# A change to a kernel

A Trainium2 kernel in Tile for eight cores. Each change is traced through the code before it is run; then its result is given, and at the end why.

## The inputs

From the reference program:

~~~python
kernel_name = 'mk_adj_preln_d4_adj_r2_d3ea9e'
~~~

The reference program's inputs, by name, type and shape, before any split over the cores:

~~~text
x: bfloat16 [8, 1024, 256]
adj: bfloat16 [8, 1024, 1024]
L0_gnn_Wq_w: bfloat16 [256, 256]
L0_gnn_Wq_b: bfloat16 [256]
L0_gnn_Wk_w: bfloat16 [256, 256]
L0_gnn_Wk_b: bfloat16 [256]
L0_gnn_Wv_w: bfloat16 [256, 256]
L0_gnn_Wv_b: bfloat16 [256]
L1_gnn_w: bfloat16 [256, 256]
L2_gnn_W: bfloat16 [256, 512]
L3_gnn_Wv: bfloat16 [256, 256]
L3_gnn_bv: bfloat16 [256]
L3_gnn_aw: bfloat16 [512, 1]
L3_gnn_ab: bfloat16 [1]
L3_gnn_Wk: bfloat16 [3, 256, 256]
L3_gnn_bk: bfloat16 [3, 256]
~~~

## The kernel

This version passes the check below.

~~~python
from concourse import mybir
from concourse.masks import make_identity
from concourse.libnrt import (
    PhysicalAddress,
    get_dma_mask_from_physical,
    logical_to_physical_core_id,
)
BF = mybir.dt.bfloat16
F32 = mybir.dt.float32
ALU = mybir.AluOpType
ACT = mybir.ActivationFunctionType
P = 128
NC = 8
D = 256
LN_EPS = 1e-5
SHARD = ("core_a", "core_b", "hbm")
def input_shard_spec():
    return {"x": (SHARD, None, None), "adj": (SHARD, None, None)}
def kernel(tc, ins, outs):
    nc = tc.nc
    out = outs[0]
    x, adj = ins["x"], ins["adj"]
    with (
        tc.sbuf_pool(name="sb", bufs=1) as sb,
        tc.sbuf_pool(name="wk", bufs=3) as wk,
        tc.psum_pool(name="ps", bufs=1) as ps,
        nc.allow_low_precision("bf16 matmul operands"),
        nc.allow_non_contiguous_dma("bias columns"),
    ):
        def mmtile(name):
            return ps.tile([P, 512], F32, name=name, tag="mm", bufs=4)
        def mmtile_bf(name):
            return ps.tile([P, 1024], BF, name=name, tag="mm", bufs=4)
        def acctile(name, w=512):
            return ps.tile([P, w], F32, name=name, tag="acc", bufs=4)
        V, S, G, T, SY = nc.vector, nc.scalar, nc.gpsimd, nc.tensor, nc.sync
        S.preload_act_table_set("natural_log_exp_and_others")
        order = tc.manual_schedule()
        order.__enter__()
        xin = [sb.tile([P, 2, D], BF, name=f"xin{g}") for g in range(4)]
        xr = x[0].rearrange("(c p) d -> p c d", p=P)
        wq = sb.tile([P, 2, D], BF, name="wq")
        wkk = sb.tile([P, 2, D], BF, name="wkk")
        bkc = sb.tile([P, 2], BF, name="bkc")
        bqc = sb.tile([P, 2], BF, name="bqc")
        adjn = [[sb.tile([P, 4, D], BF, name=f"adjn{half}{q}") for q in range(4)] for half in range(2)]
        wv = sb.tile([P, 2, D], BF, name="wv")
        bvb = sb.tile([P, D], BF, name="bvb")
        def load_adj(half, q):
            SY.dma_start(out=adjn[half][q][:], in_=adj[0, half * 512:(half + 1) * 512, q * D:(q + 1) * D].rearrange("(k p) m -> p k m", p=P))
        S.dma_start(out=wq[:], in_=ins["L0_gnn_Wq_w"][:].rearrange("(o p) d -> p o d", p=P))
        S.dma_start(out=bqc[:], in_=ins["L0_gnn_Wq_b"][:].rearrange("(o p) -> p o", p=P))
        S.dma_start(out=bkc[:], in_=ins["L0_gnn_Wk_b"][:].rearrange("(o p) -> p o", p=P))
        for g in range(4):
            SY.dma_start(out=xin[g][:], in_=xr[:, 2 * g:2 * g + 2, :])
            if g == 1:
                SY.dma_start(out=wkk[:], in_=ins["L0_gnn_Wk_w"][:].rearrange("(o p) d -> p o d", p=P))
        load_adj(0, 0)
        load_adj(0, 1)
        SY.dma_start(out=wv[:], in_=ins["L0_gnn_Wv_w"][:].rearrange("(o p) d -> p o d", p=P))
        load_adj(0, 2)
        load_adj(0, 3)
        SY.dma_start(out=bvb[:], in_=ins["L0_gnn_Wv_b"][:].unsqueeze(0).to_broadcast([P, D]))
        for q in range(4):
            load_adj(1, q)
        ident = sb.tile([P, P], BF, name="ident")
        make_identity(nc, ident[:])
        w1 = sb.tile([P, 2, D], BF, name="w1")
        SY.dma_start(out=w1[:], in_=ins["L1_gnn_w"][:].rearrange("(f p) o -> p f o", p=P))
        w2 = sb.tile([P, 2, 512], BF, name="w2")
        SY.dma_start(out=w2[:], in_=ins["L2_gnn_W"][:].rearrange("(o p) f -> p o f", p=P))
        wk3 = sb.tile([P, 3, 2, D], BF, name="wk3")
        SY.dma_start(out=wk3[:].rearrange("p k f o -> p (k f) o"), in_=ins["L3_gnn_Wk"][:].rearrange("k (f p) o -> p (k f) o", p=P))
        u = sb.tile([P, 2, 2], F32, name="u")
        ub = sb.tile([P, 2], F32, name="ub")
        ubs = sb.tile([P, 2], F32, name="ubs")
        ush = sb.tile([P, 2, 3], BF, name="ush")
        u2b = sb.tile([P, 2, P], BF, name="u2b")
        bks = sb.tile([P, D], F32, name="bks")
        wv3 = sb.tile([P, 2, D], BF, name="wv3")
        awb = sb.tile([P, 512], BF, name="awb")
        bv3b = sb.tile([P, D], BF, name="bv3b")
        abb = sb.tile([P, 1], BF, name="abb")
        bk3 = sb.tile([P, 3, D], BF, name="bk3")
        G.dma_start(out=wv3[:], in_=ins["L3_gnn_Wv"][:].rearrange("(f p) o -> p f o", p=P))
        G.dma_start(out=awb[:], in_=ins["L3_gnn_aw"][:, :].rearrange("a b -> b a").to_broadcast([P, 512]))
        G.dma_start(out=bv3b[:], in_=ins["L3_gnn_bv"][:].unsqueeze(0).to_broadcast([P, D]))
        G.dma_start(out=abb[:], in_=ins["L3_gnn_ab"][:].unsqueeze(0).to_broadcast([P, 1]))
        for k in range(3):
            G.dma_start(out=bk3[:, k], in_=ins["L3_gnn_bk"][k:k + 1].to_broadcast([P, D]))
        epsc = sb.tile([P, 1], F32, name="epsc")
        V.memset(epsc[:], LN_EPS)
        ones = sb.tile([P, P], BF, name="ones")
        V.memset(ones[:], 1.0)
        vaug = sb.tile([P, NC, 257], BF, name="vaug")
        V.memset(vaug[:, :, 256:257], 1.0)
        g2 = sb.tile([P, NC, 257], BF, name="g2")
        V.memset(g2[:, :, 256:257], 1.0)
        wtile = sb.tile([P, 512], BF, name="wtile")
        V.memset(wtile[:], 1.0)
        def stats(xa, c0, tag):
            st = wk.tile([P, 2, 6], F32, name=f"st{tag}", tag="st")
            mv = wk.tile([P, 2, 2], F32, name=f"mv{tag}", tag="mv")
            for k in range(2):
                V.bn_stats(out=st[:, k, :], in_=xa[:, c0 + k, :])
            for k in range(2):
                V.bn_aggr(out=mv[:, k, :], in_=st[:, k, :])
            return mv
        def rsqrt(mv, tag):
            rstd = wk.tile([P, 2], F32, name=f"rstd{tag}", tag="rstd")
            lnv = wk.tile([P, 2], F32, name=f"lnv{tag}", tag="lnv")
            S.activation(out=lnv[:], in_=mv[:, :, 1], func=ACT.Ln, bias=epsc[:], scale=1.0)
            S.activation(out=rstd[:], in_=lnv[:], func=ACT.Exp, scale=-0.5)
            return rstd
        def norm(xa, c0, h, tag, dve=False, alldve=False):
            mv = stats(xa, c0, tag)
            yield
            if alldve:
                rstd = rsqrt(mv, tag)
                yield
                for k in range(2):
                    V.tensor_scalar(out=h[:, c0 + k, :], in0=xa[:, c0 + k, :], scalar1=mv[:, k, 0:1], scalar2=rstd[:, k:k + 1], op0=ALU.subtract, op1=ALU.mult)
                yield
                return
            nm = wk.tile([P, 2], F32, name=f"nm{tag}", tag="nm")
            G.tensor_scalar(out=nm[:], in0=mv[:, :, 0], scalar1=-1.0, scalar2=None, op0=ALU.mult)
            rstd = rsqrt(mv, tag)
            nmr = wk.tile([P, 2], F32, name=f"nmr{tag}", tag="nmr")
            G.tensor_tensor(out=nmr[:], in0=nm[:], in1=rstd[:], op=ALU.mult)
            yield
            if dve:
                V.tensor_scalar(out=h[:, c0 + 1, :], in0=xa[:, c0 + 1, :], scalar1=mv[:, 1, 0:1], scalar2=rstd[:, 1:2], op0=ALU.subtract, op1=ALU.mult)
            for k in range(1 if dve else 2):
                S.activation(out=h[:, c0 + k, :], in_=xa[:, c0 + k, :], func=ACT.Relu, bias=nmr[:, k:k + 1], scale=rstd[:, k:k + 1])
            yield
        h0 = sb.tile([P, NC, D], BF, name="h0", tag="h", bufs=2)
        h0T = [sb.tile([P, 2, 512], BF, name=f"h0T{g}", tag=f"hT{g}", bufs=2) for g in range(2)]
        def norm0(c0, late=False):
            g, b = c0 // 2, 0
            mv = stats(xin[g], b, f"a{c0}")
            if late:
                yield
            rstd = rsqrt(mv, f"a{c0}")
            yield
            yield [V.tensor_scalar(out=h0[:, c0 + k, :], in0=xin[g][:, b + k, :], scalar1=mv[:, k, 0:1], scalar2=rstd[:, k:k + 1], op0=ALU.subtract, op1=ALU.mult) for k in range(2)]
        def tr(h, c0, n, name):
            pt = mmtile_bf(name)
            for d in range(2):
                for k in range(n):
                    T.transpose(out=pt[:, (d * n + k) * P:(d * n + k + 1) * P], in_=h[:, c0 + k, d * P:(d + 1) * P], identity=ident[:])
            return pt[:, 0:2 * n * P].rearrange("p (d n) -> p d n", d=2)
        mt = sb.tile([P, 2, D], BF, name="mt")
        qk = sb.tile([P, 2], BF, name="qk")
        wvt = sb.tile([P, 2, D], BF, name="wvt")
        kb = sb.tile([P, 2], F32, name="kb")
        kpT = sb.tile([P, 2, 1024], BF, name="kpT")
        tk = sb.tile([P, NC], F32, name="tk")
        x0b = sb.tile([P, NC, D], F32, name="x0b", tag="xa")
        x1 = sb.tile([P, NC, D], F32, name="x1", tag="xb")
        h1 = sb.tile([P, NC, D], BF, name="h1", tag="h", bufs=2)
        adjT = [[sb.tile([P, 2, 512], BF, name=f"adjT{half}_{q}") for q in range(4)] for half in range(2)]
        def aT(mc, half):
            return adjT[half][mc // 2][:, mc % 2, :]
        def tr_adj(half, q, eng, acc=False):
            pa = ps.tile([P, 1024], BF, name=f"pa{half}{q}", tag="acc", bufs=4) if acc else mmtile_bf(f"pa{half}{q}")
            for m in range(2):
                for k in range(4):
                    T.transpose(out=pa[:, m * 512 + k * P:m * 512 + (k + 1) * P], in_=adjn[half][q][:, k, m * P:(m + 1) * P], identity=ident[:])
            src = pa[:].rearrange("p (m n) -> p m n", m=2)
            if eng == "later":
                return lambda: S.copy(out=adjT[half][q][:], in_=src)
            if eng == "v":
                V.tensor_copy(out=adjT[half][q][:], in_=src)
            else:
                S.copy(out=adjT[half][q][:], in_=src)
        def kprime(half, eng, between=None):
            pkp = {}
            for i in range(2):
                pkp[i] = mmtile(f"pkp{half}{i}")
            for d in range(2):
                for i in range(2):
                    T.matmul(pkp[i][:], lhsT=mt[:, d, i * P:(i + 1) * P], rhs=h0T[half][:, d, :], start=(d == 0), stop=(d == 1))
            if between:
                between()
            for i in range(2):
                dst = kpT[:, i, half * 512:(half + 1) * 512]
                if eng[i] == "v":
                    V.tensor_scalar(out=dst, in0=pkp[i][:], scalar1=kb[:, i:i + 1], scalar2=None, op0=ALU.add)
                else:
                    S.activation(out=dst, in_=pkp[i][:], func=ACT.Identity, bias=kb[:, i:i + 1], scale=1.0)
        def keybias(half):
            pq = mmtile(f"pq{half}")
            for c in range(4):
                for d in range(2):
                    cc = half * 4 + c
                    T.matmul(pq[:, c:c + 1], lhsT=h0T[half][:, d, c * P:(c + 1) * P], rhs=qk[:, d:d + 1], start=(d == 0), stop=(d == 1))
            V.tensor_copy(out=tk[:, half * 4:half * 4 + 4], in_=pq[:, 0:4])
        def values(pr, eng):
            pv = mmtile(f"pv{pr}")
            for k in range(2):
                c = 2 * pr + k
                for d in range(2):
                    T.matmul(pv[:, k * 256:(k + 1) * 256], lhsT=h0T[c // 4][:, d, (c % 4) * P:(c % 4 + 1) * P], rhs=wvt[:, d, :], start=(d == 0), stop=(d == 1))
            src = pv[:].rearrange("p (c d) -> p c d", c=2)
            if eng == "v":
                V.tensor_copy(out=vaug[:, 2 * pr:2 * pr + 2, 0:256], in_=src)
            else:
                S.copy(out=vaug[:, 2 * pr:2 * pr + 2, 0:256], in_=src)
        deg = sb.tile([P, NC], F32, name="deg")
        part = [sb.tile([P, 4, D], F32, name=f"dsum{g}") for g in range(2)]
        def deg_g(half):
            a = adjn[half]
            G.tensor_tensor(out=part[half][:], in0=a[0][:], in1=a[1][:], op=ALU.add)
            for q in (2, 3):
                G.tensor_tensor(out=part[half][:], in0=part[half][:], in1=a[q][:], op=ALU.add)
        rdeg = sb.tile([P, NC], F32, name="rdeg")
        rdb = sb.tile([P, 1024], F32, name="rdb")
        dg = [sb.tile([P, P], BF, name=f"dg{c}") for c in range(NC)]
        prd = {}
        def degs(half):
            sl = slice(4 * half, 4 * half + 4)
            V.tensor_reduce(out=deg[:, sl], in_=part[half][:], op=ALU.add, axis=mybir.AxisListType.X)
            V.tensor_scalar(out=rdeg[:, sl], in0=deg[:, sl], scalar1=1e-6, scalar2=None, op0=ALU.max)
            V.reciprocal(out=rdeg[:, sl], in_=rdeg[:, sl])
        def diag(c, eng):
            if eng == "g":
                G.tensor_scalar(out=dg[c][:], in0=ident[:], scalar1=rdeg[:, c:c + 1], scalar2=None, op0=ALU.mult)
            else:
                S.activation(out=dg[c][:], in_=ident[:], func=ACT.Copy, scale=rdeg[:, c:c + 1])
        def degb_mm(half):
            prd[half] = mmtile(f"prd{half}")
            for k in range(4):
                T.matmul(prd[half][:, k * P:(k + 1) * P], lhsT=ones[:], rhs=dg[4 * half + k][:], start=True, stop=True)
        def degb_ev(half):
            V.tensor_copy(out=rdb[:, half * 512:(half + 1) * 512], in_=prd[half][:])
        wT = {}
        po = {}
        def score(half, k, late=False):
            pst = mmtile(f"ps{half}{k}")
            for d in range(2):
                T.matmul(pst[:], lhsT=kpT[:, d, k * P:(k + 1) * P], rhs=h0T[half][:, d, :], start=(d == 0), stop=(d == 1))
            ex = wk.tile([P, 512], BF, name=f"ex{half}{k}", tag="ex")
            S.activation(out=ex[:], in_=pst[:], func=ACT.Exp, bias=tk[:, k:k + 1], scale=1.0)
            def weigh():
                w = wk.tile([P, 512], BF, name=f"w{half}{k}", tag="w", bufs=6)
                V.tensor_tensor(out=w[:], in0=ex[:], in1=aT(k, half), op=ALU.mult)
                wT[half, k] = w
            return weigh if late else weigh()
        def pv_mm(half, i, k):
            if (half, i) not in po:
                po[half, i] = acctile(f"po{half}{i}", 257)
            T.matmul(po[half, i][:], lhsT=wT[half, k][:, i * P:(i + 1) * P], rhs=vaug[:, k, :], start=(k == 0), stop=(k == NC - 1))
        def pv(half, k):
            for i in range(4):
                pv_mm(half, i, k)
        rs0 = {}
        def epi0a(half, i):
            c = half * 4 + i
            rs0[c] = wk.tile([P, 1], F32, name=f"rs{c}", tag="rs", bufs=4)
            V.reciprocal(out=rs0[c][:], in_=po[half, i][:, 256:257])
        def epi0b(half, i):
            c = half * 4 + i
            V.scalar_tensor_tensor(out=x1[:, c, :], in0=po[half, i][:, 0:256], scalar=rs0[c][:], in1=x0b[:, c, :], op0=ALU.mult, op1=ALU.add)
        upr = [sb.tile([P, D], BF, name=f"upr{i}") for i in range(6)]
        def uprod(i):
            src, a = ((wv3[:, 0, :], wv3[:, 1, :], bv3b[:])[i // 2], i % 2)
            dst = ub[:, a:a + 1] if i >= 4 else u[:, i // 2, a:a + 1]
            V.scalar_tensor_tensor(out=upr[i][:], in0=src, scalar=1.0, in1=awb[:, a * 256:(a + 1) * 256], op0=ALU.mult, op1=ALU.mult, accum_out=dst)
        def ufin():
            V.tensor_tensor(out=ub[:, 1:2], in0=ub[:, 1:2], in1=abb[:], op=ALU.add)
            V.tensor_copy(out=ush[:, :, 0], in_=u[:, :, 0])
            V.tensor_tensor(out=ub[:, 1:2], in0=ub[:, 1:2], in1=ub[:, 0:1], op=ALU.add)
            V.tensor_scalar(out=ush[:, :, 1], in0=u[:, :, 0], scalar1=0.2, scalar2=None, op0=ALU.mult)
            V.tensor_scalar(out=ush[:, :, 2], in0=u[:, :, 1], scalar1=-0.2, scalar2=None, op0=ALU.mult)
            V.tensor_scalar(out=ubs[:, 0:1], in0=ub[:, 1:2], scalar1=0.8, scalar2=None, op0=ALU.mult)
            V.tensor_scalar(out=ubs[:, 1:2], in0=ub[:, 1:2], scalar1=-0.2, scalar2=-27.631021, op0=ALU.mult, op1=ALU.add)
            for f in range(2):
                V.tensor_scalar(out=u2b[:, f, :], in0=ones[:], scalar1=u[:, f, 1:2], scalar2=None, op0=ALU.mult)
        def h0_tr(half):
            pts = [ps.tile([P, 1024], BF, name=f"pt{half}{d}", tag="acc", bufs=4) for d in range(2)]
            for d in range(2):
                for k in range(4):
                    T.transpose(out=pts[d][:, k * P:(k + 1) * P], in_=h0[:, 4 * half + k, d * P:(d + 1) * P], identity=ident[:])
            V.tensor_scalar(out=h0T[half][:, 0, :], in0=pts[0][:, 0:512], scalar1=0.0, scalar2=None, op0=ALU.max)
            S.activation(out=h0T[half][:, 1, :], in_=pts[1][:, 0:512], func=ACT.Relu)
        n0, n2 = norm0(0), norm0(2)
        next(n0)
        next(n2)
        warm = mmtile("warm")
        for i in range(7):
            T.matmul(warm[:], lhsT=ones[:], rhs=wtile[:], start=True, stop=True)
        for i in range(2):
            pm = mmtile(f"pm{i}")
            for o in range(2):
                T.matmul(pm[:, 0:256], lhsT=wkk[:, o, i * P:(i + 1) * P], rhs=wq[:, o, :], start=(o == 0), stop=(o == 1))
            S.copy(out=mt[:, i, :], in_=pm[:, 0:256])
        pk = mmtile("pk")
        def biascols():
            for i in range(2):
                for o in range(2):
                    T.matmul(pk[:, i:i + 1], lhsT=wq[:, o, i * P:(i + 1) * P], rhs=bkc[:, o:o + 1], start=(o == 0), stop=(o == 1))
                for o in range(2):
                    T.matmul(pk[:, 2 + i:3 + i], lhsT=wkk[:, o, i * P:(i + 1) * P], rhs=bqc[:, o:o + 1], start=(o == 0), stop=(o == 1))
            S.copy(out=kb[:], in_=pk[:, 0:2])
            S.copy(out=qk[:], in_=pk[:, 2:4])
        next(n0)
        next(n2)
        h0_tr(0)
        n4 = norm0(4)
        next(n4)
        n6 = norm0(6, late=True)
        next(n6)
        biascols()
        kprime(0, "sv")
        ta = tr_adj(0, 0, "later", acc=True)
        keybias(0)
        next(n6)
        ta()
        next(n4)
        next(n6)
        tr_adj(0, 1, "v", acc=True)
        w00 = score(0, 0, late=True)
        w01 = score(0, 1, late=True)
        pvw = mmtile_bf("pvw")
        for o in range(2):
            for d in range(2):
                T.transpose(out=pvw[:, d * 256 + o * P:d * 256 + (o + 1) * P], in_=wv[:, o, d * P:(d + 1) * P], identity=ident[:])
        V.tensor_copy(out=wvt[:], in_=pvw[:, 0:512].rearrange("p (d o) -> p d o", d=2))
        h0_tr(1)
        w00()
        w01()
        score(0, 2)
        for c in range(NC):
            G.tensor_tensor(out=x0b[:, c, :], in0=xin[c // 2][:, c % 2, :], in1=bvb[:], op=ALU.add)
        G.tensor_tensor(out=bks[:], in0=bk3[:, 0, :], in1=bk3[:, 1, :], op=ALU.add)
        G.tensor_tensor(out=bks[:], in0=bks[:], in1=bk3[:, 2, :], op=ALU.add)
        values(0, "v")
        tr_adj(0, 2, "s", acc=True)
        kprime(1, "vs")
        values(1, "v")
        score(0, 3)
        deg_g(0)
        deg_g(1)
        pv(0, 0)
        keybias(1)
        tr_adj(0, 3, "v")
        pv(0, 1)
        score(0, 4)
        values(2, "v")
        pv(0, 2)
        score(0, 5)
        uprod(0)
        uprod(1)
        pv(0, 3)
        values(3, "s")
        score(0, 6)
        uprod(2)
        uprod(3)
        pv(0, 4)
        score(0, 7)
        uprod(4)
        uprod(5)
        tr_adj(1, 0, "s")
        score(1, 0)
        def last(half):
            for i in range(4):
                for k in range(5, NC):
                    pv_mm(half, i, k)
                epi0a(half, i)
                if i:
                    epi0b(half, i - 1)
                if half and i == 2:
                    next(nb4)
            epi0b(half, 3)
        last(0)
        tr_adj(1, 1, "s")
        score(1, 1)
        score(1, 2)
        tr_adj(1, 2, "v")
        pv(1, 0)
        nb0 = norm(x1, 0, h1, "b0")
        nb2 = norm(x1, 2, h1, "b2")
        nb4 = norm(x1, 4, h1, "b4")
        nb6 = norm(x1, 6, h1, "b6")
        next(nb0)
        score(1, 3)
        pv(1, 1)
        next(nb0)
        tr_adj(1, 3, "v")
        score(1, 4)
        pv(1, 2)
        next(nb2)
        score(1, 5)
        pv(1, 3)
        score(1, 6)
        score(1, 7)
        pv(1, 4)
        next(nb2)
        next(nb0)
        next(nb2)
        w2t = sb.tile([P, 4, D], BF, name="w2t")
        pw2 = mmtile_bf("pw2")
        for f in range(4):
            for o in range(2):
                T.transpose(out=pw2[:, f * 256 + o * P:f * 256 + (o + 1) * P], in_=w2[:, o, f * P:(f + 1) * P], identity=ident[:])
        last(1)
        next(nb4)
        next(nb6)
        next(nb4)
        next(nb6)
        next(nb6)
        S.copy(out=w2t[:], in_=pw2[:].rearrange("p (f o) -> p f o", f=4))
        def agg(acc, h, half, mcs):
            for mc in mcs:
                for f in range(2):
                    T.matmul(acc[half][f][:], lhsT=h[:, mc, f * P:(f + 1) * P], rhs=aT(mc, half), start=(mc == 0), stop=(mc == NC - 1))
        x2 = sb.tile([P, NC, D], F32, name="x2", tag="xa")
        h2 = sb.tile([P, NC, D], BF, name="h2", tag="h", bufs=2)
        acc = [[acctile(f"ag1{half}{f}") for f in range(2)] for half in range(2)]
        ags = {}
        def ev1(half, eng="ss"):
            ag = wk.tile([P, 2, 512], BF, name=f"ag1s{half}", tag="ag", bufs=2)
            for f in range(2):
                (S.copy if eng[f] == "s" else V.tensor_copy)(out=ag[:, f, :], in_=acc[half][f][:])
            for q in range(2):
                ags[half, q] = ag[:, :, q * 256:(q + 1) * 256]
        def ev1p(half, q):
            ag = wk.tile([P, 2, 256], BF, name=f"ag1p{half}{q}", tag=f"agp{q}", bufs=1)
            for f in range(2):
                S.copy(out=ag[:, f, :], in_=acc[half][f][:, q * 256:(q + 1) * 256])
            ags[half, q] = ag
        nn = {}
        def out1(half, pr):
            ag = ags[half, pr]
            pw = mmtile(f"pw1{half}{pr}")
            for k in range(2):
                for f in range(2):
                    T.matmul(pw[:, k * 256:(k + 1) * 256], lhsT=ag[:, f, k * P:(k + 1) * P], rhs=w1[:, f, :], start=(f == 0), stop=(f == 1))
            c0 = half * 4 + pr * 2
            V.tensor_tensor(out=x2[:, c0:c0 + 2, :], in0=pw[:].rearrange("p (c d) -> p c d", c=2), in1=x1[:, c0:c0 + 2, :], op=ALU.add)
            nn[c0] = norm(x2, c0, h2, f"c{c0}")
            next(nn[c0])
        agg(acc, h1, 0, range(0, 4))
        agg(acc, h1, 1, range(0, 4))
        degs(0)
        degs(1)
        for c in range(4):
            diag(c, "g")
        agg(acc, h1, 0, range(4, 8))
        ev1(0, "sv")
        for c in range(4, 8):
            diag(c, "s")
        agg(acc, h1, 1, range(4, 6))
        out1(0, 0)
        out1(0, 1)
        agg(acc, h1, 1, range(6, 8))
        ev1p(1, 0)
        next(nn[0])
        ev1p(1, 1)
        next(nn[0])
        degb_mm(0)
        degb_mm(1)
        out1(1, 0)
        next(nn[2])
        next(nn[2])
        out1(1, 1)
        x3 = sb.tile([P, NC, D], F32, name="x3", tag="xb")
        h3 = sb.tile([P, NC, D], BF, name="h3", tag="h", bufs=2)
        h2T = [sb.tile([P, 2, 512], BF, name=f"h2T{g}", tag=f"hT{g}", bufs=2) for g in range(2)]
        acc = [[acctile(f"ag2{half}{f}") for f in range(2)] for half in range(2)]
        pw = {}
        ag2 = {}
        def ev2(half):
            ag = wk.tile([P, 2, 512], BF, name=f"ag2s{half}", tag="ag", bufs=2)
            for f in range(2):
                V.tensor_tensor(out=ag[:, f, :], in0=acc[half][f][:], in1=rdb[:, half * 512:(half + 1) * 512], op=ALU.mult)
            for q in range(2):
                ag2[2 * half + q] = ag[:, :, q * 256:(q + 1) * 256]
        def ev2p(half):
            for q in range(2):
                ag = wk.tile([P, 2, 256], BF, name=f"ag2p{half}{q}", tag=f"agp{q}", bufs=1)
                sl = slice(q * 256, (q + 1) * 256)
                for f in range(2):
                    V.tensor_tensor(out=ag[:, f, :], in0=acc[half][f][:, sl], in1=rdb[:, half * 512 + q * 256:half * 512 + (q + 1) * 256], op=ALU.mult)
                ag2[2 * half + q] = ag
        def self2(p):
            pw[p] = mmtile(f"pw2{p}")
            for k in range(2):
                cc = 2 * p + k
                for f in range(2):
                    T.matmul(pw[p][:, k * 256:(k + 1) * 256], lhsT=h2T[cc // 4][:, f, (cc % 4) * P:(cc % 4 + 1) * P], rhs=w2t[:, f, :], start=(k == 0 and f == 0), stop=False, skip_group_check=True)
        def out2(p):
            for k in range(2):
                for f in range(2):
                    T.matmul(pw[p][:, k * 256:(k + 1) * 256], lhsT=ag2[p][:, f, k * P:(k + 1) * P], rhs=w2t[:, 2 + f, :], start=False, stop=(f == 1), skip_group_check=True)
            c0 = 2 * p
            V.scalar_tensor_tensor(out=x3[:, c0:c0 + 2, :], in0=pw[p][:].rearrange("p (c d) -> p c d", c=2), scalar=0.0, in1=x2[:, c0:c0 + 2, :], op0=ALU.max, op1=ALU.add)
            nn[c0] = norm(x3, c0, h3, f"d{c0}", dve=p == 2, alldve=p == 3)
            if p < 3:
                next(nn[c0])
        def h2_tr(half):
            src = tr(h2, 4 * half, 4, f"ph2{half}")
            (S.copy if half else V.tensor_copy)(out=h2T[half][:], in_=src)
        next(nn[4])
        agg(acc, h2, 0, range(0, 2))
        agg(acc, h2, 1, range(0, 2))
        h2_tr(0)
        next(nn[4])
        next(nn[6])
        agg(acc, h2, 0, range(2, 4))
        agg(acc, h2, 1, range(2, 4))
        next(nn[6])
        degb_ev(0)
        degb_ev(1)
        ufin()
        agg(acc, h2, 0, range(4, 8))
        ev2(0)
        h3T = [sb.tile([P, 2, 256], BF, name=f"h3T{p}") for p in range(4)]
        gB = sb.tile([P, 1024], BF, name="gB")
        ec = [sb.tile([P, 4, 2], F32, name=f"ec{g}") for g in range(2)]
        epi = [sb.tile([P, 4], F32, name=f"epi{g}") for g in range(2)]
        z1 = sb.tile([P, NC, D], F32, name="z1", tag="xa")
        rsx = sb.tile([P, NC], F32, name="rsx")
        y = sb.tile([P, NC, D], BF, name="y")
        alT = [[sb.tile([P, 512], BF, name=f"al{half}_{j}") for j in range(NC)] for half in range(2)]
        def h3_tr(p, eng="s"):
            src = tr(h3, 2 * p, 2, f"ph3{p}")
            if eng == "s":
                S.activation(out=h3T[p][:], in_=src, func=ACT.Relu)
            else:
                V.tensor_scalar(out=h3T[p][:], in0=src, scalar1=0.0, scalar2=None, op0=ALU.max)
        def rowfac(half):
            pg = mmtile(f"pg{half}")
            for k in range(2):
                for f in range(2):
                    T.matmul(pg[:, k * 256:(k + 1) * 256], lhsT=u2b[:, f, :], rhs=h3T[2 * half + k][:, f, :], start=(f == 0), stop=(f == 1))
            return lambda: S.activation(out=gB[:, half * 512:(half + 1) * 512], in_=pg[:], func=ACT.Exp, bias=ubs[:, 0:1], scale=0.8)
        def colfac(half):
            psc = ps.tile([P, 4, 3], F32, name=f"psc{half}", tag="mm", bufs=4)
            for c in range(4):
                cc = half * 4 + c
                for f in range(2):
                    T.matmul(psc[:, c, :], lhsT=h3T[cc // 2][:, f, (cc % 2) * P:(cc % 2 + 1) * P], rhs=ush[:, f, :], start=(f == 0), stop=(f == 1))
            def fin():
                S.activation(out=ec[half][:], in_=psc[:, :, 0:2], func=ACT.Exp)
                S.activation(out=epi[half][:], in_=psc[:, :, 2], func=ACT.Exp, bias=ubs[:, 1:2])
            return fin
        act_t = {}
        nec = sb.tile([P, 4], F32, name="nec")
        def act_thresholds(half, js):
            for j in js:
                e = ec[j // 4][:, j % 4, :]
                t = act_t[half, j] = wk.tile([P, 512], BF, name=f"ta{half}{j}", tag="ex")
                r = wk.tile([P, 512], F32, name=f"tr{half}{j}", tag="ag", bufs=2)
                S.activation(out=r[:], in_=gB[:, half * 512:(half + 1) * 512], func=ACT.Relu, bias=nec[:, j % 4:j % 4 + 1], scale=e[:, 0:1])
                S.activation(out=t[:], in_=r[:], func=ACT.Identity, bias=e[:, 1:2], scale=1.0)
        def alphas(todo):
            ts = []
            for n in range(len(todo) + 1):
                if n < len(todo):
                    half, j, eng = todo[n]
                    e = ec[j // 4][:, j % 4, :]
                    if (half, j) in act_t:
                        t = act_t[half, j]
                    else:
                        t = wk.tile([P, 512], BF, name=f"t{half}{j}", tag="w", bufs=6)
                        V.tensor_scalar(out=t[:], in0=gB[:, half * 512:(half + 1) * 512], scalar1=e[:, 0:1], scalar2=e[:, 1:2], op0=ALU.mult, op1=ALU.max)
                    ts.append(t)
                    if eng == "g":
                        G.tensor_tensor(out=alT[half][j][:], in0=t[:], in1=aT(j, half), op=ALU.mult)
                if n and todo[n - 1][2] == "v":
                    half, j, eng = todo[n - 1]
                    V.tensor_tensor(out=alT[half][j][:], in0=ts[n - 1][:], in1=aT(j, half), op=ALU.mult)
        pzs = {}
        def zprod(c):
            pz = acctile(f"pz{c}") if c < 4 else mmtile(f"pz{c}")
            for k in range(2):
                for f in range(2):
                    T.matmul(pz[:, k * 256:(k + 1) * 256], lhsT=h3T[c // 2][:, f, (c % 2) * P:(c % 2 + 1) * P], rhs=wk3[:, 2 - k, f, :], start=(f == 0), stop=(f == 1))
            pzs[c] = pz
        def zg(c):
            S.copy(out=g2[:, c, 0:256], in_=pzs[c][:, 0:256])
        def zz(c):
            S.copy(out=z1[:, c, :], in_=pzs[c][:, 256:512])
        def zev(c):
            zg(c)
            zz(c)
        pt1 = {}
        def hop1(c, js, n=257):
            if c not in pt1:
                pt1[c] = mmtile(f"pt1{c}")[:, 0:257] if c in (4, 5) else acctile(f"pt1{c}", 257)
            for j in js:
                T.matmul(pt1[c][:, 0:n], lhsT=alT[c // 4][j][:, (c % 4) * P:(c % 4 + 1) * P], rhs=g2[:, j, 0:n], start=(j == 1), stop=(j == (6 if c < 4 else 7)))
        def ysum(c):
            V.tensor_tensor(out=rsx[:, c:c + 1], in0=prs[:, 0:1] if c == 7 else pt1[c][:, 256:257], in1=epi[c // 4][:, c % 4:c % 4 + 1], op=ALU.add)
        def yrec(c, n=1):
            V.reciprocal(out=rsx[:, c:c + n], in_=rsx[:, c:c + n])
        def yrow_b(c):
            V.scalar_tensor_tensor(out=y[:, c, :], in0=pt1[c][:, 0:256], scalar=rsx[:, c:c + 1], in1=z1[:, c, :], op0=ALU.mult, op1=ALU.add)
        self2(0)
        h2_tr(1)
        out2(0)
        self2(1)
        out2(1)
        next(nn[0])
        next(nn[0])
        agg(acc, h2, 1, range(4, 8))
        ev2p(1)
        next(nn[2])
        next(nn[2])
        self2(2)
        self2(3)
        out2(2)
        h3_tr(0)
        out2(3)
        h3_tr(1)
        next(nn[4])
        zprod(0)
        zg(0)
        next(nn[4])
        next(nn[6])
        rowfac(0)()
        zprod(1)
        zprod(2)
        next(nn[6])
        h3_tr(2, "v")
        colfac(0)()
        zz(0)
        zev(1)
        zprod(3)
        zprod(4)
        next(nn[6])
        alphas([(0, 0, "g"), (0, 1, "v"), (0, 2, "g"), (0, 3, "v")])
        h3_tr(3)
        zev(4)
        zprod(5)
        zev(2)
        colfac(1)()
        rb = rowfac(1)
        zev(3)
        rb()
        zev(5)
        S.mul(out=nec[:], in_=ec[1][:, :, 1], mul=-1.0)
        zprod(6)
        alphas([(0, 4, "g"), (0, 5, "v"), (0, 6, "g"), (0, 7, "v"), (1, 0, "g")])
        zg(6)
        for c in range(4):
            hop1(c, [1, 0])
        for j in (3, 2, 5, 7, 4, 6):
            for c in range(4):
                hop1(c, [j])
            if j == 3:
                zprod(7)
                zg(7)
        act_thresholds(1, (6, 7))
        zz(6)
        zz(7)
        alphas([(1, j, "g" if j in (2, 4) else "v") for j in range(1, 8)])
        z0 = {}
        pzl = {}
        def zlast(c):
            pz = mmtile(f"pzz{c}")
            for f in range(2):
                T.matmul(pz[:, 0:256], lhsT=h3T[c // 2][:, f, (c % 2) * P:(c % 2 + 1) * P], rhs=wk3[:, 0, f, :], start=(f == 0), stop=(f == 1))
            pzl[c] = pz
        zlast(0)
        js1 = (1, 0, 3, 2, 5, 4, 6, 7)
        for c in range(4, 7):
            hop1(c, js1)
        prs = mmtile("prs")
        for j in js1:
            T.matmul(prs[:, 0:1], lhsT=alT[1][j][:, 384:512], rhs=g2[:, j, 256:257], start=(j == 1), stop=(j == 7))
        hop1(7, js1, 256)
        for c in range(4):
            ysum(c)
        yrec(0, 4)
        for c in range(3):
            yrow_b(c)
        ysum(4)
        yrow_b(3)
        yrec(4)
        ysum(5)
        yrow_b(4)
        yrec(5)
        yrow_b(5)
        ysum(6)
        ysum(7)
        yrec(6, 2)
        yrow_b(6)
        yrow_b(7)
        outc = [sb.tile([P, D], BF, name=f"outc{c}") for c in range(NC)]
        land = [sb.tile([P, 8, D], BF, name=f"land{c}") for c in range(NC)]
        def zlast_ev(c):
            z0[c] = wk.tile([P, D], F32, name=f"z0{c}", tag="z0")
            V.tensor_tensor(out=z0[c][:], in0=pzl[c][:, 0:256], in1=bks[:], op=ALU.add)
        zlast_ev(0)
        for c in range(NC):
            pt2 = acctile(f"pt2{c}", 256)
            for j in range(NC):
                T.matmul(pt2[:], lhsT=alT[c // 4][j][:, (c % 4) * P:(c % 4 + 1) * P], rhs=y[:, j, :], start=(j == 0), stop=(j == NC - 1))
            if c + 1 < NC:
                zlast(c + 1)
            hh = wk.tile([P, D], F32, name=f"hh{c}", tag="hh")
            V.scalar_tensor_tensor(out=hh[:], in0=pt2[:], scalar=rsx[:, c:c + 1], in1=z0[c][:], op0=ALU.mult, op1=ALU.add)
            V.scalar_tensor_tensor(out=outc[c][:], in0=hh[:], scalar=0.0, in1=x3[:, c, :], op0=ALU.max, op1=ALU.add)
            if c + 1 < NC:
                zlast_ev(c + 1)
        for c in range(NC):
            S.dma_start(out=out[0, c * P:(c + 1) * P, :], in_=outc[c][:])
        order.__exit__(None, None, None)
        with tc.collective(replica_groups=[list(range(8))], shared_outs=[l[:] for l in land], sems=NC) as cc:
            for arm in tc.SwitchCoreId([mybir.EngineType.Pool, mybir.EngineType.SP]):
                r = arm.logical % 8
                def phys(rank, arm=arm, r=r):
                    return logical_to_physical_core_id(arm.logical - r + rank, arm.node_id_4, trn_type="TRN2")
                root = phys(0)
                if r == 0:
                    cc.wait_entry_barrier(synchronizes=[l[:] for l in land])
                    inc = sum(bin(get_dma_mask_from_physical(phys(s), root)).count("1") for s in range(1, 8))
                    for c in range(NC):
                        cc.wait_inc(cc.sems[c], inc, acquire=[land[c][:]])
                        SY.dma_start(out=out[1:8, c * P:(c + 1) * P, :].rearrange("r p d -> p r d"), in_=land[c][:, 1:8, :])
                else:
                    pa = PhysicalAddress.from_phys(root, node_id=arm.node_id_4)
                    mask = get_dma_mask_from_physical(arm.pa.phys, root)
                    for c in range(NC):
                        cc.remote_dma(land[c][:, r, :], outc[c][:], remote_sem=cc.sems[c], pid=pa.pnc, routing_id=pa.rid, dma_engine_mask=mask)
~~~

## The check

Each version is built for the chip and then run in the instruction-level simulator with its race detector on. The run must end, and the outputs must be finite and agree with the reference within bounds. A version can fail by a data race, a semaphore race, a deadlock, NaN or inf, wrong values, a read of memory that it has not written, or a refusal by the build. The simulator fills memory that was never written with NaN and refuses most reads of bytes that still belong to an earlier tile. Tile gives a tile its slot at its first write; tiles of one tag take their slots in the order in which the code first writes them, while other ready work may be reordered; a deadlock over slots is found when the kernel is built. The race detector takes semaphore waits and drains, with what follows from them, as order. Queue order serves between TensorE's matmuls and transposes, except in the row-tile case below; on another engine it does not order a compute instruction's write after an earlier compute instruction's read, whatever the distance. It also counts as data races, when nothing orders them, two engines on one PSUM bank and 32-partition quadrant, reads included; two matmuls from different row tiles of one tiling mode into one bank and quadrant; and two Pool instructions in which different Q7 cores both read or both write the same 16 partitions, the cores being counted from each operand's start partition. A wait on an engine's compute instruction covers its earlier compute instructions. Most reads of SBUF or PSUM bytes last written under another tensor's name are refused, padding included.

## Change 1, to the kernel above

~~~diff
--- before.py
+++ after.py
@@ -548,12 +548,15 @@
         act_t = {}
         nec = sb.tile([P, 4], F32, name="nec")
         def act_thresholds(half, js):
+            rt = {}
             for j in js:
-                e = ec[j // 4][:, j % 4, :]
+                r = rt[j] = wk.tile([P, 512], F32, name=f"tr{half}{j}", tag="ag", bufs=2)
+                S.activation(out=r[:], in_=gB[:, half * 512:(half + 1) * 512], func=ACT.Relu, bias=nec[:, j % 4:j % 4 + 1], scale=ec[j // 4][:, j % 4, 0:1])
+                if j == js[0]:
+                    zg(7)
+            for j in js:
                 t = act_t[half, j] = wk.tile([P, 512], BF, name=f"ta{half}{j}", tag="ex")
-                r = wk.tile([P, 512], F32, name=f"tr{half}{j}", tag="ag", bufs=2)
-                S.activation(out=r[:], in_=gB[:, half * 512:(half + 1) * 512], func=ACT.Relu, bias=nec[:, j % 4:j % 4 + 1], scale=e[:, 0:1])
-                S.activation(out=t[:], in_=r[:], func=ACT.Identity, bias=e[:, 1:2], scale=1.0)
+                S.activation(out=t[:], in_=rt[j][:], func=ACT.Identity, bias=ec[j // 4][:, j % 4, 1:2], scale=1.0)
         def alphas(todo):
             ts = []
             for n in range(len(todo) + 1):
@@ -651,8 +654,7 @@
                 hop1(c, [j])
             if j == 3:
                 zprod(7)
-                zg(7)
-        act_thresholds(1, (6, 7))
+                act_thresholds(1, (6, 7))
         zz(6)
         zz(7)
         alphas([(1, j, "g" if j in (2, 4) else "v") for j in range(1, 8)])
~~~

### Trace

1. The hunks, in order.
 a. `act_thresholds`: one loop becomes two. The first writes `r = rt[j]` (tag `ag`, bufs=2, [P,512] F32) by a Relu for each j, with `zg(7)` called after the first Relu. The second writes `ta` (tag `ex`, the pool's bufs=3) by an Identity for each j. The local `e` is replaced by indexing `ec` in place.
 b. In the hop1 loop, the direct `zg(7)` after `zprod(7)` goes, and `act_thresholds(1, (6, 7))` moves from after the loop to inside `if j == 3`. `zz(6)`, `zz(7)` and the last `alphas` stay where they were.

2. New ScalarE sequence. Before: `zg(7)`, Relu6, Id6, Relu7, Id7, `zz(6)`, `zz(7)`. After: Relu6, `zg(7)`, Relu7, Id6, Id7, `zz(6)`, `zz(7)`. The instruction set is the same: `js[0]` is 6, so the test `j == js[0]` is true once, and `zg(7)` is issued once. `act_thresholds` has a single call, so no second `zg(7)` arises.

3. Names. `zg` is defined after `act_thresholds` in `kernel`. Is it bound at the call? The call stands in the hop1 loop, long after `def zg(c)`, and the closure resolves then. `pzs[7]` is set by `zprod(7)`, the line just before the call. `act_t` is filled by the second loop before `alphas` asks `if (half, j) in act_t`. The earlier `alphas` lists contain only half 0 and (1, 0), so moving the fill earlier redirects none of them.

4. Tag `ag`, two slots, now with both `r` tiles alive together. Who else uses the tag? `ev1(0, "sv")` writes ag1s0 and `ev2(0)` writes ag2s0; `ev1p` and `ev2p` use `agp0` and `agp1`. First-write order is therefore ag1s0, ag2s0, tr16, tr17. If the slots are handed out in turn:
 - tr16 takes the slot of ag1s0, whose last readers are the matmuls of `out1(0, 0)` and `out1(0, 1)`.
 - tr17 takes the slot of ag2s0, whose last readers are the matmuls of `out2(0)` and `out2(1)`.
 Both reader sets are issued on TensorE before `out2(2)`, well ahead of `zprod(7)`, and none waits on these activations. Relu7 needs no release of tr16, since two slots exist. Had there been one slot, Relu7 would wait for Id6, which stands behind it on the same in-order queue, and that would be a cycle. With bufs=2 and two trips (j = 6, 7) it does not occur.
 Bytes: ag1s0 is 2*512*2 = 2048 per partition, `r` is 512*4 = 2048. The slot size does not grow.

5. Tag `ex`, three slots. The last three `ex` tiles are ex15, ex16, ex17 from `score(1, 5..7)`, each read by its `weigh()` on VectorE inside `score`. ta16 and ta17 take two freed slots. Their readers are the multiplies of the last `alphas`, with engine "v" for 6 and 7. No later `ex` tile is allocated, so nothing waits for their release. First writes come in the order ta16, ta17, as before.

6. Inputs of the earlier Relus. `gB[:, 512:1024]` is written by `rb()`, issued before `zev(5)`. `ec[1]` is written by `colfac(1)()` before that. `nec` is written by `S.mul(out=nec[:], in_=ec[1][:, :, 1], mul=-1.0)` before `zprod(6)`. All precede the new position in program order and are whole writes of what is read: `nec[:, 2:3]` and `nec[:, 3:4]`, `ec[1][:, 2, 0:1]` and `ec[1][:, 3, 0:1]`. Same-engine read after write is not safe by queue position, but Tile tracks the dependency and emits the waits.
 Values: Relu gives max(g*e0 - e1, 0) and Identity adds e1, so t = max(g*e0, e1), as on VectorE. j=6 reads `rt[6]` with column 2 and j=7 reads `rt[7]` with column 3; the pairing holds. Each `r` is written over all 512 columns under its own name before its Identity reads it.

7. TensorE waits. After the j=3 trip, the loop runs j = 2, 5, 7, 4, 6 with four chunks each. The matmuls of j=7 read `g2[:, 7, 0:257]`: columns 0:256 from `zg(7)`, column 256 from the early memset. Is the write still traced before the read? `zg(7)` is traced within the j=3 trip and j=7 comes two trips later, so the RAW edge is recorded. Could a wait close a circle? `zg(7)` needs `zprod(7)` and, in queue order, Relu6. Relu6 needs `gB`, `ec`, `nec` and a freed `ag` slot, none dependent on any hop1 matmul. Relu7, Id6 and Id7 likewise need no hop1 result. No cycle closes. Without the nested `zg(7)`, j=7 would have read unwritten columns; it is present.

8. PSUM. `zprod(7)` takes an `mm` bank at the same place in TensorE order as before. `zg(7)` reads columns 0:256 of that bank on ScalarE after the writing matmuls. Meanwhile TensorE writes the pt1 tiles for c 0..3, which are `acctile`, so live tiles in other banks. `zz(6)` and `zz(7)` still read columns 256:512 of pz6 and pz7 before anything is reassigned: `zlast(0)` and the pt14, pt15 tiles take `mm` slots later, and their first write waits for release. The Skill says any two engines on one bank and quadrant at once collide; Tile serialises same-bank pairs within a tensor, and two live tiles never share a bank. Closed.

9. VectorE and Pool order is unaltered. In the last `alphas`, n for j=6 and 7 fetches `act_t[1, 6]` and `act_t[1, 7]`, whose writes are traced before. `w`-tag demand stays as it was, since no `t` is taken for these two.

10. Operand legality. Scales and biases are [P,1] F32 SBUF operands on ScalarE, and `r` is F32 in SBUF. Relu, Identity and Copy are filler functions carried by every activation set, by the Skill, so the reordering needs no set switch.

11. Weighing. No fault was found. The riskiest new access is Relu7's write into the second `ag` slot while tr16 is still alive, closed by `tag="ag", bufs=2` and by ag2s0 having its last readers in `out2(1)`. Next is hop1's j=7 read of `g2`, closed by `zg(7)` inside the first loop. The forecast is a pass: the change reorders independent ScalarE work.

Verdict before the run: it passes the check (chance of passing: 95 in 100).

### Result

The version passed the check.

## Why change 1 passed

A near version read memory that it had not written, or went out of bounds:

~~~text
concourse.bass_interp.WorkerFailure: Worker process crashed during simulation: 1 (exit code 1), 2 (exit code 1), 3 (exit code 1), 4 (exit code 1), 5 (exit code 1), 6 (exit code 1), 7 (exit code 1), 8 (exit code 1)
Worker 1 raised RuntimeError: Attempt to read data for sbuf tensor g2_177 (id: 42) accessed memory that's partially uninitialized
(The other workers' errors are in this exception's `raised`, and on stderr.)
~~~

From that version to this one:

~~~diff
--- before.py
+++ after.py
@@ -655,5 +655,5 @@
             if j == 3:
                 zprod(7)
-        act_thresholds(1, (6, 7))
+                act_thresholds(1, (6, 7))
         zz(6)
         zz(7)
~~~

The place where it could most easily break is the evacuation of `pzs[7]` into `g2[:, 7, 0:256]`. The change removes the direct `zg(7)` and puts it inside `act_thresholds`, after the first Relu. The hop1 trips run j = 3, then 2, 5, 7, 4, 6, and the j=7 trip reads `g2[:, j, 0:n]` with n = 257. Column 256 comes from the early `V.memset(g2[:, :, 256:257], 1.0)`; columns 0:256 of chunk 7 come only from `zg(7)`. Because `act_thresholds(1, (6, 7))` is called under `if j == 3:`, that write stands in the code before the j=7 matmuls, and Tile makes them wait for it.

In the near version the call stood after the loop, so `zg(7)` was traced after all the j=7 matmuls of chunks 0 to 3. Tile then had no earlier write of columns 0:256 to order them after, and the simulator stopped on `g2_177`, "partially uninitialized": the memset column was written, the other 256 were not. Only the call's indentation differs. The deciding rule, from the check's text and the message, is that a read must follow a write of those bytes.

The two `r` tiles alive together fit because `ag` has `bufs=2`.

On a chip. No chip run of this version is shown, and a pass in the simulator leaves that open.

The trace in hindsight. The forecast was right. Step 7 decided it: it traced `zg(7)` in the j=3 trip, ahead of j=7, and said that without it j=7 "would have read unwritten columns"; the near version, where the helper's call comes after the loop, shows that read. Step 7 miscounts in "j=7 comes two trips later": the trips run 3, 2, 5, 7, so j=7 is three trips later, with two between; the order it relies on holds. Step 4's slot count holds: two trips, two slots, and one slot would have closed a cycle (not run).

Step 9's "no `t` is taken for these two" holds as said of tag `w`: `alphas` sets `t = act_t[half, j]`, a tile of tag `ex`, so no `w` slot is taken. Step 10's "Scales and biases are [P,1] F32 SBUF operands" does not cover the Identities, whose scale is the immediate 1.0; nothing turns on it. Step 4's "Both reader sets are issued on TensorE before `out2(2)`" holds. The pass settles the doubts over slots and the slot cycle at the build, and those over banks for the simulator only.

To carry over. When a write is moved into a helper, place the helper's call, by its indentation, against the first loop trip that reads those bytes; a call one level further out can put the write after its readers.
